# First full version of a relational graph-attention layer with residual layernorms: table projection, two rolled edge passes with indirect gathers and scatters, and a normalise-and-project tail, on hand-placed semaphores

A Trainium2 kernel in raw Bass, reviewed for correctness before it was run.

## The reference

~~~python
import numpy as np
import jax
import jax.numpy as jnp
def _softmax(x, axis=-1):
    return jax.nn.softmax(x, axis=axis)
def _gelu(x):
    return jax.nn.gelu(x, approximate=True)
def _silu(x):
    return jax.nn.silu(x)
def _sigmoid(x):
    return jax.nn.sigmoid(x)
def _layernorm(x, axis=-1, eps=1e-05):
    m = jnp.mean(x, axis=axis, keepdims=True)
    v = jnp.var(x, axis=axis, keepdims=True)
    return (x - m) / jnp.sqrt(v + eps)
def _scatter_add(tgt, idx, src, axis=0):
    return tgt.at[idx].add(src)
def _segment_sum(src, seg, n):
    return jax.ops.segment_sum(src, seg, n)
kernel_name = 'mk_gnn_resnorm_d1_gnn_r16_466f2a'
def setup_inputs(seed: int=0):
    np.random.seed(seed)
    _w = jnp.asarray
    def _rec_inputs():
        import jax
        import jax.numpy as jnp
        _gk = jax.random.key(seed)
        x = -0.000202 + 1 * jax.random.normal(jax.random.fold_in(_gk, 1), (3125, 128), jnp.float32)
        src = jax.random.randint(jax.random.fold_in(_gk, 2), (100000,), 0, 3125, jnp.int32)
        dst = jax.random.randint(jax.random.fold_in(_gk, 3), (100000,), 0, 3125, jnp.int32)
        _o = jnp.argsort(dst, stable=True)
        src = src[_o]
        dst = dst[_o]
        edge_type_5 = jax.random.randint(jax.random.fold_in(_gk, 12), (100000,), 0, 5, jnp.int32)
        return (x, src, dst, edge_type_5)
    x, src, dst, edge_type_5 = _rec_inputs()
    def _L0_gnn_setup():
        import jax, jax.numpy as jnp
        import numpy as np
        N = 3125
        E = 40000
        HIDDEN = 128
        R = 5
        HEADS = 8
        HEAD_DIM = HIDDEN // HEADS
        LN_EPS = 1e-05
        def _fused_forward(node_embeddings, W_Q, W_K, W_V, attn_bias, out_proj_w, out_proj_b, ln_gamma, ln_beta, edge_index, edge_types):
            src, dst = (edge_index[0], edge_index[1])
            n = node_embeddings.shape[0]
            x_src = node_embeddings[src]
            x_dst = node_embeddings[dst]
            scale = HEAD_DIM ** 0.5
            NEG = jnp.float32(-1000000000.0)
            out = jnp.zeros((n, HEADS, HEAD_DIM), dtype=node_embeddings.dtype)
            for r in range(R):
                mask = edge_types == r
                q = jnp.einsum('eh,khd->ekd', x_dst, W_Q[r])
                k = jnp.einsum('eh,khd->ekd', x_src, W_K[r])
                v = jnp.einsum('eh,khd->ekd', x_src, W_V[r])
                logits = (q * k).sum(-1) / scale + attn_bias[r][None, :]
                masked_logits = jnp.where(mask[:, None], logits, NEG)
                max_v = jax.ops.segment_max(masked_logits, dst, num_segments=n)
                max_v = jnp.maximum(max_v, NEG)
                exp_l = jnp.where(mask[:, None], jnp.exp(masked_logits - max_v[dst]), 0.0)
                sum_exp = jax.ops.segment_sum(exp_l, dst, num_segments=n)
                attn = exp_l / (sum_exp[dst] + 1e-12)
                out = out + jax.ops.segment_sum(attn[:, :, None] * v, dst, num_segments=n)
            out = out.reshape(n, HIDDEN)
            out = out @ out_proj_w.T + out_proj_b
            h = out + node_embeddings
            mu = h.mean(-1, keepdims=True)
            var = ((h - mu) ** 2).mean(-1, keepdims=True)
            return (h - mu) / jnp.sqrt(var + LN_EPS) * ln_gamma + ln_beta
        key = jax.random.key(seed)
        ks = jax.random.split(key, 10)
        bound = float(np.sqrt(6.0 / (HIDDEN + HEAD_DIM)))
        pbound = float(np.sqrt(1.0 / HIDDEN))
        return {'node_embeddings': jax.random.normal(ks[0], (N, HIDDEN), dtype=jnp.float32), 'edge_index': jax.random.randint(ks[1], (2, E), 0, N, dtype=jnp.int64), 'edge_types': jax.random.randint(ks[2], (E,), 0, R, dtype=jnp.int64), 'W_Q': jax.random.uniform(ks[3], (R, HEADS, HIDDEN, HEAD_DIM), minval=-bound, maxval=bound, dtype=jnp.float32), 'W_K': jax.random.uniform(ks[4], (R, HEADS, HIDDEN, HEAD_DIM), minval=-bound, maxval=bound, dtype=jnp.float32), 'W_V': jax.random.uniform(ks[5], (R, HEADS, HIDDEN, HEAD_DIM), minval=-bound, maxval=bound, dtype=jnp.float32), 'attn_bias': jnp.zeros((R, HEADS), dtype=jnp.float32), 'out_proj_w': jax.random.uniform(ks[6], (HIDDEN, HIDDEN), minval=-pbound, maxval=pbound, dtype=jnp.float32), 'out_proj_b': jax.random.uniform(ks[7], (HIDDEN,), minval=-pbound, maxval=pbound, dtype=jnp.float32), 'ln_gamma': jnp.ones((HIDDEN,), dtype=jnp.float32), 'ln_beta': jnp.zeros((HIDDEN,), dtype=jnp.float32)}
    _L0_gnn_all = _L0_gnn_setup()
    _L0_gnn_in = {k: v for k, v in _L0_gnn_all.items() if k in ('W_Q', 'W_K', 'W_V', 'attn_bias', 'out_proj_w', 'out_proj_b', 'ln_gamma', 'ln_beta')}
    del _L0_gnn_all
    return {'x': x, 'src': src, 'dst': dst, 'edge_type_5': edge_type_5, 'L0_gnn_W_Q': _L0_gnn_in['W_Q'], 'L0_gnn_W_K': _L0_gnn_in['W_K'], 'L0_gnn_W_V': _L0_gnn_in['W_V'], 'L0_gnn_attn_bias': _L0_gnn_in['attn_bias'], 'L0_gnn_out_proj_w': _L0_gnn_in['out_proj_w'], 'L0_gnn_out_proj_b': _L0_gnn_in['out_proj_b'], 'L0_gnn_ln_gamma': _L0_gnn_in['ln_gamma'], 'L0_gnn_ln_beta': _L0_gnn_in['ln_beta']}
def reference(x, src, dst, edge_type_5, L0_gnn_W_Q, L0_gnn_W_K, L0_gnn_W_V, L0_gnn_attn_bias, L0_gnn_out_proj_w, L0_gnn_out_proj_b, L0_gnn_ln_gamma, L0_gnn_ln_beta):
    import jax
    import jax.numpy as jnp
    def _L0_gnn_ref(node_embeddings, edge_index, edge_types, W_Q, W_K, W_V, attn_bias, out_proj_w, out_proj_b, ln_gamma, ln_beta):
        import jax, jax.numpy as jnp
        import numpy as np
        N = 3125
        E = 40000
        HIDDEN = 128
        R = 5
        HEADS = 8
        HEAD_DIM = HIDDEN // HEADS
        LN_EPS = 1e-05
        def _fused_forward(node_embeddings, W_Q, W_K, W_V, attn_bias, out_proj_w, out_proj_b, ln_gamma, ln_beta, edge_index, edge_types):
            src, dst = (edge_index[0], edge_index[1])
            n = node_embeddings.shape[0]
            x_src = node_embeddings[src]
            x_dst = node_embeddings[dst]
            scale = HEAD_DIM ** 0.5
            NEG = jnp.float32(-1000000000.0)
            out = jnp.zeros((n, HEADS, HEAD_DIM), dtype=node_embeddings.dtype)
            for r in range(R):
                mask = edge_types == r
                q = jnp.einsum('eh,khd->ekd', x_dst, W_Q[r])
                k = jnp.einsum('eh,khd->ekd', x_src, W_K[r])
                v = jnp.einsum('eh,khd->ekd', x_src, W_V[r])
                logits = (q * k).sum(-1) / scale + attn_bias[r][None, :]
                masked_logits = jnp.where(mask[:, None], logits, NEG)
                max_v = jax.ops.segment_max(masked_logits, dst, num_segments=n)
                max_v = jnp.maximum(max_v, NEG)
                exp_l = jnp.where(mask[:, None], jnp.exp(masked_logits - max_v[dst]), 0.0)
                sum_exp = jax.ops.segment_sum(exp_l, dst, num_segments=n)
                attn = exp_l / (sum_exp[dst] + 1e-12)
                out = out + jax.ops.segment_sum(attn[:, :, None] * v, dst, num_segments=n)
            out = out.reshape(n, HIDDEN)
            out = out @ out_proj_w.T + out_proj_b
            h = out + node_embeddings
            mu = h.mean(-1, keepdims=True)
            var = ((h - mu) ** 2).mean(-1, keepdims=True)
            return (h - mu) / jnp.sqrt(var + LN_EPS) * ln_gamma + ln_beta
        return _fused_forward(node_embeddings, W_Q, W_K, W_V, attn_bias, out_proj_w, out_proj_b, ln_gamma, ln_beta, edge_index, edge_types)
    edge_index = jnp.stack([src, dst])
    x = _layernorm(x + _L0_gnn_ref(x, edge_index, edge_type_5, L0_gnn_W_Q, L0_gnn_W_K, L0_gnn_W_V, L0_gnn_attn_bias, L0_gnn_out_proj_w, L0_gnn_out_proj_b, L0_gnn_ln_gamma, L0_gnn_ln_beta), axis=-1)
    return x
_drawn_inputs = setup_inputs
def setup_inputs(seed=0):
    import zlib
    import numpy as np
    out = dict(_drawn_inputs(seed))
    spreads = {'L0_gnn_attn_bias': (0.0, 0.8),
     'L0_gnn_ln_gamma': (1.0, 0.2),
     'L0_gnn_ln_beta': (0.0, 0.1)}
    factors = {'L0_gnn_out_proj_b': 2.891}
    for name, (base, spread) in spreads.items():
        noise = np.random.default_rng([zlib.crc32(name.encode()), seed]).standard_normal(out[name].shape)
        drawn = base * np.exp(spread * noise) if base else spread * noise
        out[name] = jnp.asarray(drawn.astype(out[name].dtype))
    for name, factor in factors.items():
        out[name] = (out[name] * factor).astype(out[name].dtype)
    return out
~~~

## The kernel

A first version; none has passed the check yet.

The kernel projects every node into per-relation Q, K and V rows kept in DRAM tables. It then walks the 782 edge tiles twice: the first pass keeps a running maximum per (destination, relation) key, and the second accumulates exponentials and weighted values per key. Duplicate keys inside a tile are merged with an equality matrix, and all but the first are redirected to spare rows so that each scatter has unique indices. A tail divides by the sums, adds the relations, applies the output projection and both layernorms, and overlaps engines through one named semaphore per step.

~~~python
import concourse.bass as bass
from concourse import mybir
from contextlib import ExitStack
N = 3125
E = 100000
R = 5
H = 8
D = 16
C = 128
NB = 25
NT = 782
KEYS = N * R
PAD_ROW = KEYS
DUP_ROW = KEYS + 128
ROWS = 16128
QW = C + H
AW = C + H
NEG = -1.0e9
FAR = -1.0e30
EPS = 1e-5
F32 = mybir.dt.float32
I32 = mybir.dt.int32
U32 = mybir.dt.uint32
ALU = mybir.AluOpType
ACT = mybir.ActivationFunctionType
AX = mybir.AxisListType
class Step:
    def __init__(self, sem, inc):
        self.sem = sem
        self.inc = inc
    def wait(self, eng, times):
        eng.wait_ge(self.sem, times * self.inc)
class Queues:
    def __init__(self, nc, ctx):
        self.nc = nc
        self.ctx = ctx
        self.steps = {}
        self.lists = {"sync": [], "scalar": [], "vector": [], "gpsimd": [], "tensor": []}
    def step(self, name, inc):
        if name not in self.steps:
            self.steps[name] = Step(self.ctx.enter_context(self.nc.semaphore("s_" + name)), inc)
        return self.steps[name]
    def loop(self, count, body, rolled):
        for _, name, inc, _, _ in body:
            self.step(name, inc)
        for key in self.lists:
            mine = [b for b in body if b[0] == key]
            if mine:
                self.lists[key].append((count, mine, rolled))
    def once(self, eng, name, inc, after, emit):
        self.step(name, inc)
        self.lists[eng].append((1, [(eng, name, inc, after, emit)], False))
    def turn(self, eng, mine, i):
        for _, name, inc, after, emit in mine:
            for a in after:
                if len(a) == 3:
                    self.steps[a[0]].wait(eng, a[2])
                elif not isinstance(i, int) or i + 1 + a[1] > 0:
                    self.steps[a[0]].wait(eng, i + (1 + a[1]))
            emit(eng, i).then_inc(self.steps[name].sem, inc)
    def emit(self, key, eng):
        for count, mine, rolled in self.lists[key]:
            if rolled:
                with eng.Fori(0, count) as i:
                    self.turn(eng, mine, i)
            else:
                for i in range(count):
                    self.turn(eng, mine, i)
def build(nc, x, src, dst, typ, wq, wk, wv, bias, wo, bo, gamma, beta, out):
    ctx = ExitStack()
    with ctx:
        def sb(name, shape, dt=F32):
            return ctx.enter_context(nc.sbuf_tensor(name, shape, dt))
        def ps(name, shape, dt=F32):
            return ctx.enter_context(nc.psum_tensor(name, shape, dt))
        KV = nc.dram_tensor("KVtab", [ROWS, 2 * C], F32).ap()
        QT = nc.dram_tensor("Qtab", [ROWS, QW], F32).ap()
        MX = nc.dram_tensor("MXtab", [ROWS, H], F32).ap()
        ACC = nc.dram_tensor("ACCtab", [ROWS, AW], F32).ap()
        xs = sb("xs", [128, NB, C])
        xT = sb("xT", [128, NB * 128])
        aggT = sb("aggT", [128, NB * 128])
        W = sb("W", [128, 3, R, C])
        woS = sb("woS", [128, C])
        woT = sb("woT", [128, C])
        bb = sb("bb", [128, R, H])
        bob = sb("bob", [128, C])
        gab = sb("gab", [128, C])
        beb = sb("beb", [128, C])
        ident = sb("ident", [128, 128])
        tri = sb("tri", [128, 128])
        pid = sb("pid", [128, 1])
        nat = sb("nat", [112, 3, 7, 128], I32)
        natf = sb("natf", [112, 3, 7, 128])
        keyf = sb("keyf", [128, 784])
        kvf = sb("kvf", [128, 784])
        keyi = sb("keyi", [128, 784], U32)
        kvi = sb("kvi", [128, 784], U32)
        stg = sb("stg", [128, 2, R, 2 * C])
        stq = sb("stq", [128, 2, R, QW])
        pp = [ps(f"pp{i}", [128, 512]) for i in range(8)]
        q = Queues(nc, ctx)
        once, loop = q.once, q.loop
        once("gpsimd", "id0", 1, [], lambda e, i: e.memset(ident[:, :], 0.0))
        once("gpsimd", "id", 1, [("id0", None, 1)], lambda e, i: e.affine_select(
            out=ident[:, :], in_=ident[:, :], compare_op=ALU.not_equal, fill=1.0, base=0,
            pattern=[[-1, 128]], channel_multiplier=1))
        once("gpsimd", "tri0", 1, [], lambda e, i: e.memset(tri[:, :], 1.0))
        once("gpsimd", "tri", 1, [("tri0", None, 1)], lambda e, i: e.affine_select(
            out=tri[:, :], in_=tri[:, :], compare_op=ALU.is_gt, fill=0.0, base=0,
            pattern=[[-1, 128]], channel_multiplier=1))
        once("gpsimd", "pid", 1, [], lambda e, i: e.iota(
            pid[:, :], [[0, 1]], base=0, channel_multiplier=1, allow_small_or_imprecise_dtypes=True))
        once("vector", "nz", 1, [], lambda e, i: e.memset(nat[:, :, 6, :], 0))
        once("vector", "xz", 1, [], lambda e, i: e.memset(xs[:, 24, :], 0.0))
        for k, a in enumerate((dst, src, typ)):
            for c in range(6):
                once("sync", f"nat{k}", 16, [], lambda e, i, k=k, a=a, c=c: e.dma_start(
                    nat[:, k, c, :], a[c * 14336:(c + 1) * 14336].rearrange("(t p) -> t p", p=128)))
            once("sync", f"nat{k}", 16, [("nz", None, 1)], lambda e, i, k=k, a=a: e.dma_start(
                nat[0:109, k, 6, :], a[6 * 14336:6 * 14336 + 109 * 128].rearrange("(t p) -> t p", p=128)))
            once("sync", f"nat{k}", 16, [("nz", None, 1)], lambda e, i, k=k, a=a: e.dma_start(
                nat[109:110, k, 6, 0:32], a[781 * 128:E].rearrange("(t p) -> t p", t=1)))
        once("scalar", "xl", 16, [], lambda e, i: e.dma_start(
            xs[:, 0:24, :], x[0:3072, :].rearrange("(b p) c -> p b c", p=128)))
        once("scalar", "xl", 16, [("xz", None, 1)], lambda e, i: e.dma_start(xs[0:53, 24, :], x[3072:N, :]))
        for k, a in enumerate((wq, wk, wv)):
            for r in range(R):
                once("scalar", "wl", 16, [], lambda e, i, k=k, a=a, r=r: e.dma_start(
                    W[:, k, r, :].rearrange("p (k d) -> p k d", d=D), a[r].rearrange("k h d -> h k d")))
        once("scalar", "wl", 16, [], lambda e, i: e.dma_start(woS[:, :], wo))
        once("scalar", "wl", 16, [], lambda e, i: e.dma_start(
            bb[:, :, :].rearrange("p r h -> p (r h)"),
            bias.rearrange("r h -> (r h)").partition_broadcast(128)))
        for dst_, a in ((bob, bo), (gab, gamma), (beb, beta)):
            once("scalar", "wl", 16, [], lambda e, i, d=dst_, a=a: e.dma_start(d[:, :], a.partition_broadcast(128)))
        once("vector", "natf", 1, [("nat0", None, 8), ("nat1", None, 8), ("nat2", None, 8)],
             lambda e, i: e.tensor_copy(natf[:, :, :, :], nat[:, :, :, :]))
        once("vector", "natk", 1, [("natf", None, 1)], lambda e, i: e.scalar_tensor_tensor(
            natf[:, 0, :, :], natf[:, 0, :, :], 5.0, natf[:, 2, :, :], ALU.mult, ALU.add))
        once("vector", "natv", 1, [("natk", None, 1)], lambda e, i: e.scalar_tensor_tensor(
            natf[:, 1, :, :], natf[:, 1, :, :], 5.0, natf[:, 2, :, :], ALU.mult, ALU.add))
        for k in range(2):
            for c in range(7):
                once("tensor", f"kt{k}", 1, [("natv", None, 1), ("id", None, 1)],
                     lambda e, i, k=k, c=c: e.transpose(
                         pp[2 * k + c // 4][:, (c % 4) * 112:(c % 4) * 112 + 112], natf[:, k, c, :],
                         ident[0:112, 0:112]))
        for k, (f, w) in enumerate(((keyf, keyi), (kvf, kvi))):
            once("vector", f"kf{k}", 1, [(f"kt{k}", None, 7)],
                 lambda e, i, k=k, f=f: e.tensor_copy(f[:, 0:448], pp[2 * k][:, 0:448]))
            once("vector", f"kf{k}", 1, [(f"kt{k}", None, 7)],
                 lambda e, i, k=k, f=f: e.tensor_copy(f[:, 448:784], pp[2 * k + 1][:, 0:336]))
        once("vector", "kpad", 1, [("kf0", None, 2), ("pid", None, 1)], lambda e, i: e.tensor_scalar(
            keyf[32:64, 781:782], pid[32:64, :], float(PAD_ROW), None, ALU.add))
        once("vector", "kpad", 1, [("kf0", None, 2), ("pid", None, 1)], lambda e, i: e.tensor_scalar(
            keyf[64:128, 781:782], pid[64:128, :], float(PAD_ROW), None, ALU.add))
        once("vector", "keyi", 1, [("kpad", None, 2)], lambda e, i: e.tensor_copy(keyi[:, :], keyf[:, :]))
        once("vector", "kvi", 1, [("kf1", None, 2)], lambda e, i: e.tensor_copy(kvi[:, :], kvf[:, :]))
        once("tensor", "wot", 1, [("wl", None, 20), ("id", None, 1)],
             lambda e, i: e.transpose(pp[4][:, 0:128], woS[:, :], ident[:, :]))
        once("vector", "wot2", 1, [("wot", None, 1)], lambda e, i: e.tensor_copy(woT[:, :], pp[4][:, 0:128]))
        for s in range(2):
            once("vector", "stb", 1, [("wl", None, 20)],
                 lambda e, i, s=s: e.tensor_copy(stq[:, s, :, C:QW], bb[:, :, :]))
        body = [
            ("tensor", "xt", 1, [("xl", None, 2), ("id", None, 1), ("xtc", -2)],
             lambda e, b: e.transpose(pp[5 + b % 2][:, 0:128], xs[:, b, :], ident[:, :])),
            ("vector", "xtc", 1, [("xt", 0)],
             lambda e, b: e.tensor_copy(xT[:, b * 128:(b + 1) * 128], pp[5 + b % 2][:, 0:128])),
        ]
        loop(NB, body, False)
        once("tensor", "pfree", 1, [("kf0", None, 2), ("kf1", None, 2), ("wot2", None, 1), ("xtc", None, NB)],
             lambda e, i: e.transpose(pp[7][:, 0:128], ident[:, :], ident[:, :]))
        def project(e, b, col, psum, width):
            k, c = divmod(col, 640)
            return e.matmul(psum[:, 0:width], xT[:, b * 128:(b + 1) * 128],
                            W[:, k, :, :].rearrange("p r c -> p (r c)")[:, c:c + width], start=True, stop=True)
        body = []
        cuts = ((0, 512), (512, 128), (640, 512), (1152, 128), (1280, 512), (1792, 128))
        for n, (col, width) in enumerate(cuts):
            who = ("vector", "scalar")[n % 2]
            wide = width == 512
            bank = (0, 4, 1, 5, 2, 6)[n]
            if width == 512:
                bank = n // 2
            else:
                bank = 4 + n // 2
            body.append(("tensor", f"pj{n}", 1, [("pfree", None, 1), (f"pc{n}", -1)],
                         lambda e, b, col=col, width=width, bank=bank: project(e, b, col, pp[bank], width)))
            r0, r1 = ((0, 4), (4, 5))[n % 2]
            def put(e, b, n=n, bank=bank, r0=r0, r1=r1, width=width, who=who):
                s = pp[bank][:, 0:width].rearrange("p (r c) -> p r c", c=C)
                k = n // 2
                d = stq[:, b % 2, r0:r1, 0:C] if k == 0 else stg[:, b % 2, r0:r1, (k - 1) * C:k * C]
                if who == "vector":
                    if k == 0:
                        return e.tensor_scalar(d, s, 0.25, None, ALU.mult)
                    return e.tensor_copy(d, s)
                return e.activation(d, s, ACT.Copy, scale=0.25 if k == 0 else 1.0)
            body.append((("vector", "scalar")[n % 2], f"pc{n}", 1, [(f"pj{n}", 0), ("tabq" if n < 2 else "tabk", -2)], put))
        body.append(("sync", "tabq", 16, [("pc0", 0), ("pc1", 0), ("stb", None, 2)], lambda e, b: e.dma_start(
            QT[b * 640:(b + 1) * 640, :].rearrange("(p r) c -> p (r c)", r=R),
            stq[:, b % 2, :, :].rearrange("p r c -> p (r c)"))))
        body.append(("sync", "tabk", 16, [("pc2", 0), ("pc3", 0), ("pc4", 0), ("pc5", 0)], lambda e, b: e.dma_start(
            KV[b * 640:(b + 1) * 640, :].rearrange("(p r) c -> p (r c)", r=R),
            stg[:, b % 2, :, :].rearrange("p r c -> p (r c)"))))
        loop(NB, body, False)
        general(nc, ctx, q, sb, pp, locals())
        finish(nc, ctx, q, sb, pp, locals())
        block = ctx.enter_context(nc.Block())
        @block.sync
        def _(e):
            q.emit("sync", e)
            q.steps["tabq"].wait(e, NB)
            q.steps["tabk"].wait(e, NB)
            q.steps["mx0"].wait(e, 1)
            q.steps["acc0"].wait(e, 1)
            q.steps["gsm"].wait(e, NT)
            q.steps["gsa"].wait(e, NT)
            q.steps["outd"].wait(e, 2)
        @block.scalar
        def _(e):
            q.emit("scalar", e)
        @block.vector
        def _(e):
            q.emit("vector", e)
        @block.gpsimd
        def _(e):
            q.emit("gpsimd", e)
        @block.tensor
        def _(e):
            q.emit("tensor", e)
def general(nc, ctx, q, sb, pp, v):
    once, loop = q.once, q.loop
    KV, QT, MX, ACC = v["KV"], v["QT"], v["MX"], v["ACC"]
    keyf, keyi, kvi, ident, tri, pid, aggT = (v[k] for k in ("keyf", "keyi", "kvi", "ident", "tri", "pid", "aggT"))
    fillm = sb("fillm", [128, H])
    filla = sb("filla", [128, AW])
    kc = sb("g_kc", [128, 1])
    ki = sb("g_ki", [128, 1], U32)
    vi = sb("g_vi", [128, 1], U32)
    gkv = sb("g_kv", [128, 2 * C])
    gq = sb("g_q", [128, QW])
    gm = sb("g_m", [128, H])
    ga = sb("g_a", [128, AW])
    prod = sb("g_prod", [128, C])
    lg = sb("g_lg", [128, H])
    L = sb("g_L", [128, NT * H])
    ne = sb("g_ne", [128, 128])
    eq = sb("g_eq", [128, 128])
    tmp = sb("g_tmp", [128, 128])
    dup = sb("g_dup", [128, 1])
    dfar = sb("g_dfar", [128, 1])
    wf = sb("g_wf", [128, 1])
    wi = sb("g_wi", [128, 1], U32)
    widx = sb("g_widx", [128, NT], U32)
    X = sb("g_X", [128, H, 128])
    mx = sb("g_mx", [128, H])
    ex = sb("g_ex", [128, H])
    EV = sb("g_EV", [128, AW])
    up = sb("g_up", [128, AW])
    KR, LB0, LB1, TT = pp[0][:, 0:128], pp[1], pp[2], pp[3][:, 0:AW]
    at = bass.ds
    def gather(buf, tab, idx):
        return lambda e, i: e.indirect_dma_start(buf[:, :], None, tab, bass.IndirectOffsetOnAxis(idx[:, 0:1], 0))
    def scatter(buf, tab, idx):
        return lambda e, i: e.indirect_dma_start(tab, bass.IndirectOffsetOnAxis(idx[:, 0:1], 0), buf[:, :], None)
    def row_of(col):
        return lambda e, i: e.matmul(KR, col[:, 0:1].broadcast_to([128, 128]), ident[:, :], start=True, stop=True)
    def spread(e, i):
        for h in range(H):
            last = e.matmul((LB0, LB1)[h // 4][:, (h % 4) * 128:(h % 4 + 1) * 128],
                            lg[:, h:h + 1].broadcast_to([128, 128]), ident[:, :], start=True, stop=True)
        return last
    once("vector", "fm", 1, [], lambda e, i: e.memset(fillm[:, :], NEG))
    once("vector", "fa", 1, [], lambda e, i: e.memset(filla[:, :], 0.0))
    once("sync", "mx0", 16, [("fm", None, 1)], lambda e, i: e.dma_start(
        MX.rearrange("(p r) c -> p r c", p=128), fillm[:, None, :].broadcast_to([128, ROWS // 128, H])))
    once("sync", "acc0", 16, [("fa", None, 1)], lambda e, i: e.dma_start(
        ACC.rearrange("(p r) c -> p r c", p=128), filla[:, None, :].broadcast_to([128, ROWS // 128, AW])))
    once("vector", "dfar", 1, [("pid", None, 1)], lambda e, i: e.tensor_scalar(
        dfar[:, :], pid[:, :], float(DUP_ROW), None, ALU.add))
    loop(NT, [
        ("vector", "akc", 1, [("kpad", None, 2), ("adup", -1), ("awf", -1), ("akr", -1)],
         lambda e, i: e.tensor_copy(kc[:, :], keyf[:, at(i, 1)])),
        ("vector", "aki", 1, [("keyi", None, 1), ("agq", -1), ("agm", -1)],
         lambda e, i: e.tensor_copy(ki[:, :], keyi[:, at(i, 1)])),
        ("vector", "avi", 1, [("kvi", None, 1), ("agk", -1)],
         lambda e, i: e.tensor_copy(vi[:, :], kvi[:, at(i, 1)])),
        ("gpsimd", "agk", 16, [("avi", 0), ("tabk", None, NB), ("aprod", -1)], gather(gkv, KV, vi)),
        ("gpsimd", "agq", 16, [("aki", 0), ("tabq", None, NB), ("alg", -1)], gather(gq, QT, ki)),
        ("gpsimd", "agm", 16, [("aki", 0), ("mx0", None, 1), ("gsm", -1), ("amx2", -1)], gather(gm, MX, ki)),
        ("tensor", "akr", 1, [("akc", 0), ("id", None, 1), ("aeq", -1), ("pc0", None, NB)], row_of(kc)),
        ("vector", "ane", 1, [("akr", 0), ("akc", 0), ("aX0", -1), ("aX1", -1)], lambda e, i: e.tensor_scalar(
            ne[:, :], KR, kc[:, 0:1], FAR, ALU.not_equal, ALU.mult)),
        ("vector", "aeq", 1, [("akr", 0), ("akc", 0), ("adup", -1)], lambda e, i: e.tensor_scalar(
            eq[:, :], KR, kc[:, 0:1], None, ALU.is_equal)),
        ("vector", "atmp", 1, [("aeq", 0), ("tri", None, 1), ("adup", -1)], lambda e, i: e.tensor_tensor(
            tmp[:, :], eq[:, :], tri[:, :], ALU.mult)),
        ("vector", "adup", 1, [("atmp", 0), ("awf", -1)], lambda e, i: e.tensor_reduce(
            dup[:, :], tmp[:, :], AX.X, ALU.add)),
        ("vector", "adup1", 1, [("adup", 0)], lambda e, i: e.tensor_scalar(
            dup[:, :], dup[:, :], 0.0, None, ALU.is_gt)),
        ("vector", "awf0", 1, [("akc", 0), ("dfar", None, 1), ("awi", -1)], lambda e, i: e.tensor_tensor(
            wf[:, :], dfar[:, :], kc[:, :], ALU.subtract)),
        ("vector", "awf1", 1, [("awf0", 0), ("adup1", 0)], lambda e, i: e.tensor_tensor(
            wf[:, :], wf[:, :], dup[:, :], ALU.mult)),
        ("vector", "awf", 1, [("awf1", 0)], lambda e, i: e.tensor_tensor(
            wf[:, :], wf[:, :], kc[:, :], ALU.add)),
        ("vector", "awi", 1, [("awf", 0), ("gsm", -1)], lambda e, i: e.tensor_copy(wi[:, :], wf[:, :])),
        ("vector", "awx", 1, [("awf", 0)], lambda e, i: e.tensor_copy(widx[:, at(i, 1)], wf[:, :])),
        ("vector", "aprod", 1, [("agk", 0), ("agq", 0), ("alg0", -1)], lambda e, i: e.tensor_tensor(
            prod[:, :], gkv[:, 0:C], gq[:, 0:C], ALU.mult)),
        ("vector", "alg0", 1, [("aprod", 0), ("abc", -1)], lambda e, i: e.tensor_reduce(
            lg[:, :], prod[:, :].rearrange("p (h d) -> p h d", d=D), AX.X, ALU.add)),
        ("vector", "alg", 1, [("alg0", 0), ("agq", 0)], lambda e, i: e.tensor_tensor(
            lg[:, :], lg[:, :], gq[:, C:QW], ALU.add)),
        ("vector", "aL", 1, [("alg", 0)], lambda e, i: e.tensor_copy(L[:, at(i * H, H)], lg[:, :])),
        ("tensor", "abc", 1, [("alg", 0), ("aX0", -1), ("aX1", -1), ("pc2", None, NB), ("pc4", None, NB)], spread),
        ("vector", "aX0", 1, [("abc", 0), ("ane", 0), ("amx", -1)], lambda e, i: e.tensor_tensor(
            X[:, 0:4, :], LB0[:, :].rearrange("p (h j) -> p h j", h=4),
            ne[:, None, :].broadcast_to([128, 4, 128]), ALU.add)),
        ("vector", "aX1", 1, [("abc", 0), ("ane", 0), ("amx", -1)], lambda e, i: e.tensor_tensor(
            X[:, 4:8, :], LB1[:, :].rearrange("p (h j) -> p h j", h=4),
            ne[:, None, :].broadcast_to([128, 4, 128]), ALU.add)),
        ("vector", "amx", 1, [("aX0", 0), ("aX1", 0), ("gsm", -1)], lambda e, i: e.tensor_reduce(
            mx[:, :], X[:, :, :], AX.X, ALU.max)),
        ("vector", "amx2", 1, [("amx", 0), ("agm", 0)], lambda e, i: e.tensor_tensor(
            mx[:, :], mx[:, :], gm[:, :], ALU.max)),
        ("gpsimd", "gsm", 16, [("amx2", 0), ("awi", 0), ("agm", 0)], scatter(mx, MX, wi)),
    ], True)
    loop(NT, [
        ("vector", "bkc", 1, [("beq", -1), ("bkr", -1), ("gsm", None, NT), ("akr", None, NT), ("abc", None, NT)],
         lambda e, i: e.tensor_copy(kc[:, :], keyf[:, at(i, 1)])),
        ("vector", "bki", 1, [("bgm", -1), ("bga", -1)],
         lambda e, i: e.tensor_copy(ki[:, :], keyi[:, at(i, 1)])),
        ("vector", "bvi", 1, [("bgk", -1)], lambda e, i: e.tensor_copy(vi[:, :], kvi[:, at(i, 1)])),
        ("vector", "bwi", 1, [("gsa", -1), ("awx", None, NT)],
         lambda e, i: e.tensor_copy(wi[:, :], widx[:, at(i, 1)])),
        ("gpsimd", "bgk", 16, [("bvi", 0), ("bev", -1)], gather(gkv, KV, vi)),
        ("gpsimd", "bgm", 16, [("bki", 0), ("bsub", -1)], gather(gm, MX, ki)),
        ("gpsimd", "bga", 16, [("bki", 0), ("acc0", None, 1), ("gsa", -1), ("bup", -1)], gather(ga, ACC, ki)),
        ("tensor", "bkr", 1, [("bkc", 0), ("beq", -1)], row_of(kc)),
        ("vector", "beq", 1, [("bkr", 0), ("bkc", 0), ("btt", -1)], lambda e, i: e.tensor_scalar(
            eq[:, :], KR, kc[:, 0:1], None, ALU.is_equal)),
        ("vector", "bsub", 1, [("bgm", 0), ("bexp", -1), ("aL", None, NT)], lambda e, i: e.tensor_tensor(
            ex[:, :], L[:, at(i * H, H)], gm[:, :], ALU.subtract)),
        ("scalar", "bexp", 1, [("bsub", 0), ("btt", -1)], lambda e, i: e.activation(
            EV[:, C:AW], ex[:, :], ACT.Exp)),
        ("vector", "bev", 1, [("bexp", 0), ("bgk", 0), ("btt", -1)], lambda e, i: e.tensor_tensor(
            EV[:, 0:C].rearrange("p (h d) -> p h d", d=D), gkv[:, C:2 * C].rearrange("p (h d) -> p h d", d=D),
            EV[:, C:AW, None].broadcast_to([128, H, D]), ALU.mult)),
        ("tensor", "btt", 1, [("bev", 0), ("beq", 0), ("bup", -1), ("pc5", None, NB)], lambda e, i: e.matmul(
            TT, eq[:, :], EV[:, :], start=True, stop=True)),
        ("vector", "bup", 1, [("btt", 0), ("bga", 0), ("gsa", -1)], lambda e, i: e.tensor_tensor(
            up[:, :], ga[:, :], TT, ALU.add)),
        ("gpsimd", "gsa", 16, [("bup", 0), ("bwi", 0), ("bga", 0)], scatter(up, ACC, wi)),
    ], True)
    ca = sb("c_a", [128, R, AW])
    cs = sb("c_s", [128, R, H])
    cg = sb("c_g", [128, C])
    loop(NB, [
        ("sync", "cld", 16, [("gsa", None, NT), ("cmul", -1)], lambda e, b: e.dma_start(
            ca[:, :, :].rearrange("p r c -> p (r c)"),
            ACC[b * 640:(b + 1) * 640, :].rearrange("(p r) c -> p (r c)", r=R))),
        ("vector", "ceps", 1, [("cld", 0), ("cmul", -1)], lambda e, b: e.tensor_scalar(
            cs[:, :, :], ca[:, :, C:AW], 1e-12, None, ALU.add)),
        ("vector", "crec", 1, [("ceps", 0)], lambda e, b: e.reciprocal(cs[:, :, :], cs[:, :, :])),
    ] + [
        ("vector", f"cm{r}", 1, [("crec", 0)], lambda e, b, r=r: e.tensor_tensor(
            ca[:, r, 0:C].rearrange("p (h d) -> p h d", d=D), ca[:, r, 0:C].rearrange("p (h d) -> p h d", d=D),
            cs[:, r, :, None].broadcast_to([128, H, D]), ALU.mult)) for r in range(R)
    ] + [
        ("vector", "cmul", 1, [(f"cm{r}", 0) for r in range(R)] + [("ctr", -1)], lambda e, b: e.tensor_reduce(
            cg[:, :], ca[:, :, 0:C].rearrange("p r c -> p c r"), AX.X, ALU.add)),
        ("tensor", "ctr", 1, [("cmul", 0), ("agg", -1)], lambda e, b: e.transpose(
            pp[4][:, 0:128], cg[:, :], ident[:, :])),
        ("vector", "agg", 1, [("ctr", 0)], lambda e, b: e.tensor_copy(
            aggT[:, b * 128:(b + 1) * 128], pp[4][:, 0:128])),
    ], False)
def finish(nc, ctx, q, sb, pp, v):
    loop = q.loop
    xs, aggT, woT, bob, gab, beb, out = (v[k] for k in ("xs", "aggT", "woT", "bob", "gab", "beb", "out"))
    hb = sb("f_h", [128, 2, C])
    st = sb("f_st", [128, 2, 6])
    mv = sb("f_mv", [128, 2, 2])
    sd = sb("f_sd", [128, 2])
    res = v["xT"][:, :].rearrange("p (b c) -> p b c", c=C)
    epst = sb("f_eps", [128, 1])
    q.once("vector", "feps", 1, [], lambda e, i: e.memset(epst[:, :], EPS))
    def stats(p, src, before):
        return [
            ("vector", f"{p}bs", 1, before, lambda e, b: e.bn_stats(st[:, b % 2, :], src(b))),
            ("vector", f"{p}ba", 1, [(f"{p}bs", 0)], lambda e, b: e.bn_aggr(mv[:, b % 2, :], st[:, b % 2, :])),
            ("scalar", f"{p}sq", 1, [(f"{p}ba", 0), ("feps", None, 1)], lambda e, b: e.activation(
                sd[:, b % 2:b % 2 + 1], mv[:, b % 2, 1:2], ACT.Sqrt, bias=epst[:, 0:1])),
            ("vector", f"{p}rc", 1, [(f"{p}sq", 0)], lambda e, b: e.reciprocal(
                sd[:, b % 2:b % 2 + 1], sd[:, b % 2:b % 2 + 1])),
            ("vector", f"{p}nm", 1, [(f"{p}rc", 0)], lambda e, b: e.tensor_scalar(
                src(b), src(b), mv[:, b % 2, 0:1], sd[:, b % 2:b % 2 + 1], ALU.subtract, ALU.mult)),
        ]
    h = lambda b: hb[:, b % 2, :]
    body = [
        ("tensor", "fo", 1, [("agg", None, NB), ("fh0", -1)], lambda e, b: e.matmul(
            pp[6][:, 0:128], aggT[:, b * 128:(b + 1) * 128], woT[:, :], start=True, stop=True)),
        ("vector", "fh0", 1, [("fo", 0), ("fcp", -1)], lambda e, b: e.tensor_tensor(h(b), pp[6][:, 0:128], bob[:, :], ALU.add)),
        ("vector", "fh1", 1, [("fh0", 0)], lambda e, b: e.tensor_tensor(h(b), h(b), xs[:, b, :], ALU.add)),
    ] + stats("f", h, [("fh1", 0)]) + [
        ("vector", "fg", 1, [("fnm", 0)], lambda e, b: e.tensor_tensor(h(b), h(b), gab[:, :], ALU.mult)),
        ("vector", "fb", 1, [("fg", 0)], lambda e, b: e.tensor_tensor(h(b), h(b), beb[:, :], ALU.add)),
        ("vector", "fx", 1, [("fb", 0)], lambda e, b: e.tensor_tensor(h(b), h(b), xs[:, b, :], ALU.add)),
    ] + stats("g", h, [("fx", 0)]) + [
        ("vector", "fcp", 1, [("gnm", 0), ("pj5", None, NB)], lambda e, b: e.tensor_copy(res[:, b, :], h(b))),
    ]
    loop(NB, body, False)
    q.once("sync", "outd", 16, [("fcp", None, NB)], lambda e, i: e.dma_start(
        out[0:3072, :].rearrange("(b p) c -> p b c", p=128), res[:, 0:24, :]))
    q.once("sync", "outd", 16, [("fcp", None, NB)], lambda e, i: e.dma_start(out[3072:N, :], res[0:53, 24, :]))
_INS = ["x", "src", "dst", "edge_type_5", "L0_gnn_W_Q", "L0_gnn_W_K", "L0_gnn_W_V", "L0_gnn_attn_bias",
        "L0_gnn_out_proj_w", "L0_gnn_out_proj_b", "L0_gnn_ln_gamma", "L0_gnn_ln_beta"]
def kernel(**inputs):
    import numpy as np
    import concourse.bacc as bacc
    from concourse.bass_utils import run_bass_kernel_spmd
    nc = bacc.Bacc("TRN2", target_bir_lowering=False, num_devices=1)
    arrays, args = {}, []
    for name in _INS:
        a = np.ascontiguousarray(inputs[name])
        arrays["in_" + name] = a
        args.append(nc.dram_tensor("in_" + name, a.shape, mybir.dt.from_np(a.dtype), kind="ExternalInput").ap())
    args.append(nc.dram_tensor("out_0", (N, C), F32, kind="ExternalOutput").ap())
    build(nc, *args)
    r = run_bass_kernel_spmd(nc, [arrays], core_ids=[0])
    return r.results[0]["out_0"]
~~~

## The check

The check is the build for the chip, then a run in the instruction-level simulator with its race detector on. The run must end, and the outputs must be finite and agree with the reference within bounds. The ways it can end:

A. it passes
B. a data race: two accesses to the same memory (SBUF, PSUM or DRAM) that nothing orders, a PSUM bank conflict among them
C. a semaphore race: a wait that different increments can meet, or an increment or clear that is not ordered with a wait and can change what the wait sees
D. deadlock or hang: instructions wait on each other for ever, whether the build finds the cycle, the simulator stops, or the run times out
E. NaN or inf turns up in an output or on the way
F. wrong values: finite, but they differ from the reference by more than the check allows
G. a read of memory that was never written or still holds another tile's data, or an access out of bounds
H. the build refuses the kernel: no space, an operand or instruction that the hardware rules do not allow, or a check of the builder such as low-precision accumulation
I. the chip stops the program with an error

## The review, before the run

**Space.** SBUF comes to about 140 KiB per partition, the largest pieces being `L` at 25 KB and `xs`, `xT`, `aggT` at 12.8 KB each. PSUM is exactly eight banks. About 119 semaphores are named, and the largest value is 782·16 = 12512.

**Indices.** 6·14336 + 109·128 = 99968, and 32 edges remain, so `nat` is fully loaded or zeroed. Pad keys are 15657..15752, and QT is written to row 15999. Duplicate rows are 15753..15880, below ROWS = 16128. Rows laid out as (b·128+p)·5+r match `dst*5+typ`. `tri` keeps p > j, so the first occurrence keeps the real row and scatter indices are unique.

**One-time loads.** `nat0..2` wait for 8 of 8, `wl` for 20 of 20, and `xl` for 2 of 2. Each wait is for the whole total, so the order of completion does not matter. The zero fills are ordered by `nz` and `xz`.

**PSUM banks.** Key transposes use banks 0–3, `wot` bank 4 and `xt` banks 5/6. `pfree` gates the projections on every reader of those. Projections use banks 0, 1, 2, 4, 5, 6, each guarded by `(pc{n}, -1)`. `KR`, `LB0` and `LB1` wait for `pc0`, `pc2` and `pc4` at NB. `TT` in bank 3 is free after `pfree`. Banks 4 and 6 in the tail are ordered through `tabq`/`tabk` and the gathers. `spread` increments only on its last matmul, which is sound because matmuls complete in order.

**Pass A and pass B.** Each gather waits for the previous trip's reader (`aprod`, `alg`, `amx2`, `bev`, `bsub`, `bup`). `gsm` and `gsa` are waited for before the next gather of the same table. At most one DMA per semaphore is in flight, so these counts are unambiguous. `awf0` does not name `awx`, but `alg0` waits for `aprod`, a later Vector step, before the next trip. No cycle appears in the queue orders.

**Numerics.** FAR and NEG are finite, and empty rows give 0·1e12 = 0. Query scale, bias, per-relation softmax and both layernorms agree with the reference. Keys are exact in fp32.

**Least trusted: the double-buffered table stores.** `pc0` and `pc1` refill `stq[:, b % 2]` after `("tabq" if n < 2 else "tabk", -2)`, which is a wait for (b−1)·16. The `tabq` step on sync waits only for `("pc0", 0), ("pc1", 0), ("stb", None, 2)`. It never waits for its own previous transfer.

At b = 2, Vector waits for `tabq >= 16` before rewriting slot 0. Store 0, which reads slot 0, and store 1, which reads slot 1, may both have been issued. Store 1 needs only `pc0[1]` and `pc1[1]`, and nothing makes it wait for `pc0[2]`.

Both stores add 16 to the same semaphore. The value 16 can come from store 0, from store 1, or from a mix such as 10 + 6. The Trainium skill's page "DMA: Bandwidth & Descriptors" says that completion is not FIFO per issuing engine and asks for one semaphore per in-flight slot.

So the wait does not prove that store 0 has finished reading `stq[:, 0]`. `tabk` has the same form with `stg` and `pc2..pc5`. These are the only partial waits on a DMA semaphore with two transfers outstanding. A semaphore per parity, or a wait on the previous store before issuing, would close it.

A detector that treats one queue as in-order would let this through. The other doubt is the builder interface: `eng.Fori`, positional `tensor_reduce` arguments, and named `sbuf_tensor` calls.

Chances: A 15%, B 9%, C 54%, D 4%, E 1%, F 3%, G 2%, H 11%, I 1%.

Forecast: C

## The result

The version failed with a semaphore race.

~~~text
SemaphoreRace: DVE (I-902) waits for semaphore $140 s_tabq >= 16, which can be met by SP (I-85) (incremented it to 16) and also by SP (I-94) (incremented it to 32): on hardware the wait may pass after either.
~~~

## The repair

A later version passed the same check. Against the failing version:

~~~diff
--- before.py
+++ after.py
@@ -25,20 +25,30 @@
 ACT = mybir.ActivationFunctionType
 AX = mybir.AxisListType
 class Step:
-    def __init__(self, sem, inc):
-        self.sem = sem
+    def __init__(self, sems, inc):
+        self.sems = sems
         self.inc = inc
     def wait(self, eng, times):
-        eng.wait_ge(self.sem, times * self.inc)
+        if len(self.sems) == 1:
+            eng.wait_ge(self.sems[0], times * self.inc)
+        else:
+            eng.wait_ge(self.sems[(times - 1) % len(self.sems)], ((times - 1) // len(self.sems) + 1) * self.inc)
+    def wait_all(self, eng, times):
+        for t in range(max(times - len(self.sems), 0), times):
+            self.wait(eng, t + 1)
+    def end(self, ins, i):
+        ins.then_inc(self.sems[0] if len(self.sems) == 1 else self.sems[i % len(self.sems)], self.inc)
 class Queues:
     def __init__(self, nc, ctx):
         self.nc = nc
         self.ctx = ctx
         self.steps = {}
+        self.tick = ctx.enter_context(nc.semaphore("tick"))
         self.lists = {"sync": [], "scalar": [], "vector": [], "gpsimd": [], "tensor": []}
     def step(self, name, inc):
         if name not in self.steps:
-            self.steps[name] = Step(self.ctx.enter_context(self.nc.semaphore("s_" + name)), inc)
+            inc, n = inc if isinstance(inc, tuple) else (inc, 1)
+            self.steps[name] = Step([self.ctx.enter_context(self.nc.semaphore(f"s_{name}_{k}")) for k in range(n)], inc)
         return self.steps[name]
     def loop(self, count, body, rolled):
         for _, name, inc, _, _ in body:
@@ -50,22 +60,24 @@
     def once(self, eng, name, inc, after, emit):
         self.step(name, inc)
         self.lists[eng].append((1, [(eng, name, inc, after, emit)], False))
-    def turn(self, eng, mine, i):
+    def turn(self, eng, mine, i, key, rolled):
         for _, name, inc, after, emit in mine:
             for a in after:
                 if len(a) == 3:
-                    self.steps[a[0]].wait(eng, a[2])
+                    self.steps[a[0]].wait_all(eng, a[2])
                 elif not isinstance(i, int) or i + 1 + a[1] > 0:
                     self.steps[a[0]].wait(eng, i + (1 + a[1]))
-            emit(eng, i).then_inc(self.steps[name].sem, inc)
+            if key == "gpsimd" and rolled:
+                eng.sem_inc(self.tick, 1)
+            self.steps[name].end(emit(eng, i), i)
     def emit(self, key, eng):
         for count, mine, rolled in self.lists[key]:
             if rolled:
                 with eng.Fori(0, count) as i:
-                    self.turn(eng, mine, i)
+                    self.turn(eng, mine, i, key, rolled)
             else:
                 for i in range(count):
-                    self.turn(eng, mine, i)
+                    self.turn(eng, mine, i, key, rolled)
 def build(nc, x, src, dst, typ, wq, wk, wv, bias, wo, bo, gamma, beta, out):
     ctx = ExitStack()
     with ctx:
@@ -199,10 +211,10 @@
                     return e.tensor_copy(d, s)
                 return e.activation(d, s, ACT.Copy, scale=0.25 if k == 0 else 1.0)
             body.append((("vector", "scalar")[n % 2], f"pc{n}", 1, [(f"pj{n}", 0), ("tabq" if n < 2 else "tabk", -2)], put))
-        body.append(("sync", "tabq", 16, [("pc0", 0), ("pc1", 0), ("stb", None, 2)], lambda e, b: e.dma_start(
+        body.append(("sync", "tabq", (16, 2), [("pc0", 0), ("pc1", 0), ("stb", None, 2)], lambda e, b: e.dma_start(
             QT[b * 640:(b + 1) * 640, :].rearrange("(p r) c -> p (r c)", r=R),
             stq[:, b % 2, :, :].rearrange("p r c -> p (r c)"))))
-        body.append(("sync", "tabk", 16, [("pc2", 0), ("pc3", 0), ("pc4", 0), ("pc5", 0)], lambda e, b: e.dma_start(
+        body.append(("sync", "tabk", (16, 2), [("pc2", 0), ("pc3", 0), ("pc4", 0), ("pc5", 0)], lambda e, b: e.dma_start(
             KV[b * 640:(b + 1) * 640, :].rearrange("(p r) c -> p (r c)", r=R),
             stg[:, b % 2, :, :].rearrange("p r c -> p (r c)"))))
         loop(NB, body, False)
@@ -212,8 +224,8 @@
         @block.sync
         def _(e):
             q.emit("sync", e)
-            q.steps["tabq"].wait(e, NB)
-            q.steps["tabk"].wait(e, NB)
+            q.steps["tabq"].wait_all(e, NB)
+            q.steps["tabk"].wait_all(e, NB)
             q.steps["mx0"].wait(e, 1)
             q.steps["acc0"].wait(e, 1)
             q.steps["gsm"].wait(e, NT)
~~~

## Which parts matter

Each of these was run through the same check:

- only the part of the repair at lines 38 to 38 (from `self.lists = {"sync": [], "scalar": [], "vector": [], "gpsimd": [], "t`) of the failing version: failed with a semaphore race, as before
- the repair without its part at lines 202 to 216 (from `body.append(("sync", "tabq", 16, [("pc0", 0), ("pc1", 0), ("stb", None`) of the failing version: failed with a semaphore race ("SemaphoreRace: DVE (I-902) waits for semaphore $141 s_tabq_0 >= 16, which can be met by SP (I-85) (incremented it to 16) and also by SP (I-94) (incremented it to 32): on hardware the wait may pass after either.")

## Why

**The fault.** The `QT` table stores are issued by this step, which has one semaphore for all trips:

`body.append(("sync", "tabq", 16, [("pc0", 0), ("pc1", 0), ("stb", None, 2)], ...`

The refill of the staging slot waits on it through `("tabq" if n < 2 else "tabk", -2)`. In `turn` this becomes `self.steps[a[0]].wait(eng, i + (1 + a[1]))`, a wait for (b−1)·16. It is skipped while `i + 1 + a[1] > 0` is false, so the first one is at b = 2, for 16.

On Vector only `pc0` waits on `tabq` (`pc1` runs on Scalar), and only its trip b = 2 waits for exactly 16. DVE (I-902) therefore belongs to `pc0` at b = 2.

The SP numbers fit too, counting each wait and each DMA as one instruction. After the `tabq` store of b = 0 come the four waits and the store of `tabk`, then the three waits and the store of `tabq` at b = 1. That is nine instructions, and 85 + 9 = 94.

Besides the one-time `stb` and the `tabk` waits of trip 0 queued before it, store 1 needs `pc0` and `pc1` of trip 1. Nothing makes it wait for store 0 to complete or for the Vector wait of trip 2. Both stores can be in flight when Vector waits for 16, and both add to the same semaphore. In the simulated run store 0 raised it to 16 and store 1 to 32. The tool objects that the wait may pass after either, so it does not prove that store 0 has finished reading `stq[:, 0]`, which `pc0` then overwrites.

`tabk` with `pc2` to `pc5` and `stg` has the same form. The tool stopped at `tabq`, so the `tabk` half is read from the code.

**What removes it.** `(16, 2)` on `tabq` and `tabk` gives each slot parity its own semaphore, with the indexing in `Step.wait` and `Step.end`. Store b now adds to semaphore b % 2. At b = 2 `times` is 1, so `pc0` waits for semaphore 0 to reach 16. The next store on semaphore 0 is store 2, and it waits for `pc0` and `pc1` of trip 2, each of which comes after its own wait. Only store 0 can meet the wait. This is a cure, not a silencing of the check.

The run without the part at lines 202 to 216 decides it. With single semaphores the same race returned, now on `s_tabq_0`.

`wait_all` is the companion change for waits on the total. With 25 stores semaphore 0 ends at 13·16 and semaphore 1 at 12·16, and `wait_all` waits for both. For a step with one semaphore it reduces to the old wait.

**What is unrelated.** The `tick` semaphore and `eng.sem_inc(self.tick, 1)` do not touch this race. Creating the semaphore alone failed as before, and the run with all of the repair except lines 202 to 216 kept `tick` and still failed.

**Not settled.** No run takes `tick` out of the full repair, so whether the check needs it for another reason is open. No run changes only one of `tabq` and `tabk`. A smaller repair would add `("tabq", -1)` and `("tabk", -1)` to the waits of the two stores, so that one store per semaphore is in flight; not run.

## On a chip

It can do harm on a chip. The Trainium skill's page "DMA: Bandwidth & Descriptors" says that the engines of one DMA finish independently and that two DMAs in flight on one semaphore can fill each other's count, with stale data observed on trn2 in one such program. Here Vector or Scalar could overwrite a slot that store 0 is still reading, so block 0's table rows could receive block 2's values; no run above shows this on hardware.

## The review in hindsight

The review was right, in place and in letter. The deciding step was to ask of each partial wait on a DMA semaphore how many transfers could be outstanding: "It never waits for its own previous transfer", followed by the numbers at b = 2. The tool named the same wait and the same two stores, and the repair uses one of the two cures the review proposed, a semaphore per parity.

One sentence is looser than it should be: "The value 16 can come from store 0, from store 1, or from a mix such as 10 + 6." If both stores spread over the same 16 DMA engines, store 1's increment on an engine is a strongly ordered write that lands after store 0's earlier writes on that engine. Sixteen increments from store 1 alone would then imply that store 0 had landed. The harmful case is the mix, where some engines have counted twice and others not at all. The conclusion does not change.

## What to carry to other kernels

When a buffer is double-buffered and drained by DMA, count how many transfers on one semaphore can be in flight at each wait. If a wait asks for less than everything issued and a later transfer that did not wait for the earlier one may already be running, the value does not say which transfer finished.
Give each slot its own semaphore, as the passing version does, and check that the next transfer on that semaphore cannot be issued before the wait has passed. Let a wait for the total of all transfers then cover every one of those semaphores.
